# A change to a kernel

A Trainium2 kernel in raw Bass. Each change is traced through the code before it is run; then its result is given, and at the end why.

## The inputs

The reference program's inputs, by name, type and shape:

~~~text
L0_attn_x: float32 [2, 512, 256]
L0_attn_W_in: float32 [1312, 256]
L0_attn_conv_w: float32 [768, 4]
L0_attn_conv_b: float32 [768]
L0_attn_dt_bias: float32 [32]
L0_attn_A_log: float32 [32]
L0_attn_D: float32 [32]
L0_attn_norm_w: float32 [512]
L0_attn_W_out: float32 [256, 512]
L0_ffn_gate_w: float32 [256, 768]
L0_ffn_up_w: float32 [256, 768]
L0_ffn_down_w: float32 [768, 256]
L0_ffn_gate_scale: float32 [768]
L0_ffn_up_scale: float32 [768]
L0_ffn_down_scale: float32 [256]
~~~

## The kernel

This version passes the check below. Parts that the changes do not touch are left out, as marked.

~~~python
from contextlib import ExitStack
import concourse.bass as bass
from concourse import mybir
ALU = mybir.AluOpType
ACT = mybir.ActivationFunctionType
F32 = mybir.dt.float32
F32R = mybir.dt.float32r
BF16 = mybir.dt.bfloat16
U32 = mybir.dt.uint32
P = 128
LC = 64
NS = 128
HP = 16
LN_EPS = 1e-5
RMS_EPS = 1e-6
DT_MIN, DT_MAX = 0.001, 0.1
EXPONENT = 0x7F800000
E4M3_MIN_NORMAL = 2.0 ** -6
ROUND_TO_E4M3 = 1.5 * 2.0 ** 20
CONV_ORDER = (4, 5, 0, 1, 2, 3)
BANKS = [
    [("xn_0", 0), ("w_c0", 0), ("conv_3", 0), ("dtok", 1)] + [("xtok", n) for n in range(8)]
# ... lines 23 to 35 left out
def number_jobs():
    found = {}
    for k, users in enumerate(BANKS):
        before, fills = None, 0
        for job in users:
            fills += job[0] not in ("inter", "down")
            found[job] = k, before, fills
            before = job
    return found
def mamba_and_ffn_block(nc, x, w_in, conv_w, conv_b, dt_bias, a_log, d_skip, norm_w, w_out,
                        gate_w, up_w, down_w, gate_scale, up_scale, down_scale, out):
    NB, S, DIM = x.shape
    H = a_log.shape[0]
    HID = norm_w.shape[0]
    CONV = conv_w.shape[0]
    I = gate_w.shape[1]
    TAPS = conv_w.shape[1]
    NT = S // P
    NN = NB * NT
    NC = S // LC
    KT = DIM // P
    NM = HID // P
    NV = CONV // P
    NI = I // P
    NG = H // 2
    GM = NG // NM
    SH = S // 2
    NP = NI * 2 * NB
    Z_STEPS = (4, 5, 6, 7)
    BY_TANH = NP // 2
    JOB = number_jobs()
    with ExitStack() as ctx:
        def sb(name, shape, dt=F32):
            return ctx.enter_context(nc.sbuf_tensor(name, shape, dt))
        def sem(name):
            return ctx.enter_context(nc.semaphore(name))
        bank = [ctx.enter_context(nc.psum_tensor(f"bank{i}", [P, 512], F32)) for i in range(8)]
        cs_dram = nc.dram_tensor("cs_scratch", [NB, H, S], F32).ap()
# ... lines 74 to 88 left out
        half_gscale = sb("half_gscale", [P, NI])
        guscale = sb("guscale", [P, NI])
        w_hi = sb("w_hi", [P, KT, 2 * HID + 2 * NS + H], F32R)
        w_lo = sb("w_lo", [P, KT, 2 * HID + 2 * NS + H], F32R)
        woT = sb("woT", [P, NM, DIM])
        diag_d = sb("diag_d", [P, NM, P])
        gate_q = sb("gate_q", [P, KT, I], F32R)
        up_q = sb("up_q", [P, KT, I], F32R)
        down_q = sb("down_q", [P, NI, DIM], F32R)
        x_sb = sb("x_sb", [P, NN, DIM])
        stats = sb("stats", [P, NT, 6])
        meanvar = sb("meanvar", [P, NT, 2])
        var_eps = sb("var_eps", [P, NT])
        rstd = sb("rstd", [P, NT])
        shift = sb("shift", [P, NT])
        xn = sb("xn", [P, NT, DIM])
        xn_hi = sb("xn_hi", [P, NB, KT, S], F32R)
        xn_lo = sb("xn_lo", [P, NB, KT, S], F32R)
        xbc = sb("xbc", [P, NB, NV, S])
        sz = sb("sz", [P, NB, NM, S])
        dtA = sb("dtA", [P, S])
        csT = sb("csT", [H, S])
        dtok = sb("dtok", [P, NB, NT, H])
        rest1 = sb("rest1", [P, NT, H])
        da_hi = sb("da_hi", [P, NT, H], BF16)
        da_mid = sb("da_mid", [P, NT, H], BF16)
        da_lo = sb("da_lo", [P, NT, H], BF16)
        cs_s = sb("cs_s", [P, NB, NG, NC])
        decay_in = sb("decay_in", [P, NB, NT, H])
        decay_out = sb("decay_out", [P, NB, NT, H])
        decay_all = sb("decay_all", [P, NB, NC, H])
        cbm = sb("cbm", [P, 2, 2, LC])
        mix = sb("mix", [P, 3, NG, P])
        xdiag = sb("xdiag", [P, 2, 2, HID])
        xdt = sb("xdt", [P, 2, HID])
        xw = sb("xw", [P, 2, HID])
        btok = sb("btok", [P, 2, 2, NS])
        state = sb("state", [P, 3, HID])
        inter = sb("inter", [P, 2, HID])
        square = sb("square", [P, NM, P])
        sq2 = sb("sq2", [P, 2, P])
        sqsum = sb("sqsum", [P, P])
        ms = sb("ms", [P, 2])
        rrms = sb("rrms", [P, 2])
        fuse = sb("fuse", [P, 3, SH])
        fuse_hi = sb("fuse_hi", [P, 3, SH], F32R)
        fuse_lo = sb("fuse_lo", [P, 3, SH], F32R)
        ffn = sb("ffn", [P, 2, DIM])
        mix_flat = mix[:, :, :, :].rearrange("p n g t -> p (n g t)")
        w_nat = mix_flat[:, 0:10 * DIM].rearrange("p (r k) -> p r k", k=DIM)
        w_dt_nat = mix_flat[:, 10 * DIM:11 * DIM]
        wo_nat = mix_flat[:, 11 * DIM:11 * DIM + 2 * HID].rearrange("p (r k) -> p r k", k=HID)
        magic = [mix_flat[:, 11 * DIM + 2 * HID:11 * DIM + 2 * HID + KT * I],
                 xdiag[:, :, :, :].rearrange("p n e q -> p (n e q)")[:, 0:KT * I]]
        xbc_flat = xbc[:, 1, :, :].rearrange("p v t -> p (v t)")
        gate_nat = xbc_flat[:, 0:KT * I]
        up_nat = xbc_flat[:, KT * I:2 * KT * I]
        down_nat = sz[:, 1, :, :].rearrange("p m t -> p (m t)")[:, 0:KT * I]
        full = [sem(f"bank{i}_full") for i in range(8)]
        x_in = [sem(f"x_in{h}") for h in range(NN // 2)]
        w_a_in, w_b_in, w_c_in, w_out_in = sem("w_a_in"), sem("w_b_in"), sem("w_c_in"), sem("w_out_in")
        gate_in, up_in, down_in = sem("gate_in"), sem("up_in"), sem("down_in")
        front_params_in, norm_w_in, d_skip_in, scales_in = (
            sem(n) for n in ("front_params_in", "norm_w_in", "d_skip_in", "scales_in"))
        ident_zero, ident_ready = sem("ident_zero"), sem("ident_ready")
        masks_step, masks_ready = sem("masks_step"), sem("masks_ready")
        zeros_ready, half_ready = sem("zeros_ready"), sem("half_ready")
        stats_done, meanvar_done, var_ready, rstd_ready, xn_ready = (
            sem(n) for n in ("stats_done", "meanvar_done", "var_ready", "rstd_ready", "xn_ready"))
        shift_ready = sem("shift_ready")
        w_hi_ready, w_lo_ready, wo_ready = sem("w_hi_ready"), sem("w_lo_ready"), sem("wo_ready")
        expo_step, magic_ready, added, ffn_q_ready = (
            sem("expo_step"), sem("magic_ready"), sem("added"), sem("ffn_q_ready"))
        xn_hi_ready, xn_lo_ready = sem("xn_hi_ready"), sem("xn_lo_ready")
        dt_exp, dt_ln, dt_clipped, da_ready = sem("dt_exp"), sem("dt_ln"), sem("dt_clipped"), sem("da_ready")
        a_exp, a_neg = sem("a_exp"), sem("a_neg")
        dtok_ready, dtok_step, da_split = sem("dtok_ready"), sem("dtok_step"), sem("da_split")
        csT_ready, cs_stored, decays_ready, cs_s_ready = (
            sem(n) for n in ("csT_ready", "cs_stored", "decays_ready", "cs_s_ready"))
        cs_spread = [sem(f"cs_spread{i}") for i in range(3)]
        tap_done, tap_step, conv_done, silu_done, sz_ready = (
            sem(n) for n in ("tap_done", "tap_step", "conv_done", "silu_done", "sz_ready"))
        cbm_ready, xdt_ready, xdiag_ready, xw_ready, btok_ready, diag_ready = (
            sem(n) for n in ("cbm_ready", "xdt_ready", "xdiag_ready", "xw_ready", "btok_ready", "diag_ready"))
        state_scaled, state_ready, inter_done, inter_zero, inter_ready = (
            sem(n) for n in ("state_scaled", "state_ready", "inter_done", "inter_zero", "inter_ready"))
        seg_ready, seg_capped, seg_exp, mix_ready = (
            sem("seg_ready"), sem("seg_capped"), sem("seg_exp"), sem("mix_ready"))
        half_scales_ready, scales_ready, tanh_applied = (
            sem(n) for n in ("half_scales_ready", "scales_ready", "tanh_applied"))
# ... lines 179 to 184 left out
        def wait_filled(eng, name, n=0):
            k, _, fills = JOB[name, n]
            eng.wait_ge(full[k], fills)
            return bank[k]
        def bank_of(name, n=0):
            return bank[JOB[name, n][0]]
        def states_before(c):
            return c - c // NC
        def wait_states_made(eng, n):
            c = 2 * n + 1 if (2 * n + 1) % NC != NC - 1 else 2 * n
            eng.wait_ge(state_ready, states_before(c) + 1)
        def by_head(ap, shape):
            return ap.unsqueeze(2).broadcast_to(shape)
        def read_out(name, n):
            kind, _, i = name.rpartition("_")
            i = int(i) if i.isdigit() else 0
            return {
                "w": lambda: (w_lo_ready, 1 + ("b0", "b1", "a0", "a1", "c0", "c1").index(name[2:])),
                "wo": lambda: (wo_ready, 2 * i + 2),
# ... lines 204 to 213 left out
                "btcb": lambda: (cbm_ready, 4 * n + 4),
                "s": lambda: (state_ready, states_before(n) + 1),
                "inter": lambda: (inter_ready, n + 1),
                "y": lambda: (y_ready, n + 1),
# ... lines 218 to 221 left out
        def _(sp):
            w_rows = w_in[0:10 * P, :].rearrange("(r p) k -> p r k", p=P)
            def load_x(h):
                b, half = divmod(h, 2)
                sp.dma_start(x_sb[:, 2 * h:2 * h + 2, :],
                             x[b, half * SH:(half + 1) * SH, :].rearrange("(t p) k -> p t k", p=P)).then_inc(x_in[h], 16)
# ... lines 228 to 242 left out
            with nc.allow_non_contiguous_dma(reason="small parameters"):
                for m in range(NM):
                    sp.dma_start(dcol[:, m:m + 1], bass.AP(tensor=d_skip.tensor, offset=m * (P // HP),
                                                           ap=[[1, P // HP], [0, HP], [1, 1]])).then_inc(d_skip_in, 16)
                sp.dma_start(gscale[:, :], gate_scale.rearrange("(m p) -> p m", p=P)).then_inc(scales_in, 16)
                sp.dma_start(uscale[:, :], up_scale.rearrange("(m p) -> p m", p=P)).then_inc(scales_in, 16)
                sp.dma_start(dscale[:, :], down_scale.partition_broadcast(P)).then_inc(scales_in, 16)
            def store_cs(b):
                sp.wait_ge(csT_ready, b + 1)
                sp.dma_start(cs_dram[b], csT[:, :]).then_inc(cs_stored, 16)
            def spread_cs(n):
# ... lines 254 to 263 left out
                for j in range(2):
                    src = bass.AP(tensor=cs_dram.tensor, offset=(b * H + j) * S + t * P,
                                  ap=[[0, LC], [2 * S, NG], [1, P]])
                    sp.dma_start(mix[j * LC:(j + 1) * LC, n % 3, :, :], src).then_inc(cs_spread[n % 3], 16)
            def store(n):
                b, t = divmod(n, NT)
                sp.wait_ge(res_ready, n + 1)
                sp.dma_start(out[b, t * P:(t + 1) * P, :], x_sb[:, n, :]).then_inc(stored, 16)
# ... lines 272 to 274 left out
            store_cs(1)
            for n in range(3, NN):
                spread_cs(n)
                if n >= 5:
                    store(n - 5)
            for n in range(NN - 5, NN):
                store(n)
            sp.wait_ge(stored, 16 * NN)
        @block.gpsimd
        def _(pool):
# ... lines 285 to 297 left out
            def reciprocal_std(b):
                pool.wait_ge(var_ready, b + 1)
                pool.wait_ge(half_ready, 1)
                pool.tensor_tensor(rstd[:, :], var_eps[:, :], minus_half[:, :], ALU.pow).then_inc(rstd_ready, 1)
            def round_weights(i, nat, q, arrived):
                pool.wait_ge(magic_ready, i + 1)
                pool.wait_ge(arrived, 16)
                pool.tensor_tensor(nat, nat, magic[i % 2], ALU.add).then_inc(added, 1)
                pool.wait_ge(added, i + 1)
                pool.tensor_tensor(q[:, :, :].rearrange("p k i -> p (k i)"), nat, magic[i % 2],
                                   ALU.subtract).then_inc(ffn_q_ready, 1)
            def segments(n, parts=(0, 1)):
                b, t = divmod(n, NT)
                pool.wait_ge(cs_spread[n % 3], 32 * (n // 3 + 1))
                pool.wait_ge(cs_s_ready, 4 * (b + 1))
                for part in parts:
                    gs = slice(part * NG // 2, (part + 1) * NG // 2)
                    seg = mix[:, n % 3, gs, :].rearrange("p g (e l) -> p g e l", l=LC)
                    at_s = cs_s[:, b, gs, 2 * t:2 * t + 2]
                    pool.tensor_tensor(seg, at_s.unsqueeze(3).broadcast_to([P, NG // 2, 2, LC]), seg,
                                       ALU.subtract).then_inc(seg_ready, 1)
            def decayed_x(n):
                b, t = divmod(n, NT)
                pool.wait_ge(decays_ready, 3 * (b + 1))
                pool.wait_ge(xdt_ready, n + 1)
                if n >= 2:
                    wait_states_made(pool, n - 2)
                pool.tensor_tensor(xw[:, n % 2, :].rearrange("p (h q) -> p h q", q=HP),
                                   xdt[:, n % 2, :].rearrange("p (h q) -> p h q", q=HP),
                                   by_head(decay_out[:, b, t, :], [P, H, HP]), ALU.mult).then_inc(xw_ready, 1)
            def fuse_low(k):
                pool.wait_ge(hi_ready, k + 1)
                if k >= 3:
                    pool.wait_ge(down_done, k - 2)
                pool.tensor_tensor(fuse_lo[:, k % 3, :], fuse[:, k % 3, :], fuse_hi[:, k % 3, :].bitcast(F32),
                                   ALU.subtract).then_inc(lo_ready, 1)
            def add_ffn(n):
                pool.wait_ge(ffn_out, n + 1)
                pool.tensor_tensor(x_sb[:, n, :], x_sb[:, n, :], ffn[:, n % 2, :], ALU.add).then_inc(ffn_added, 1)
            def sum_squares(n):
                pool.wait_ge(square_ready, n + 1)
                pool.tensor_tensor(sq2[:, :, :], square[:, 0:2, :], square[:, 2:4, :], ALU.add).then_inc(sq2_ready, 1)
                pool.wait_ge(sq2_ready, n + 1)
                if n:
                    wait_filled(pool, "out", n - 1)
                pool.tensor_tensor(sqsum[:, :], sq2[:, 0, :], sq2[:, 1, :], ALU.add).then_inc(sqsum_ready, 1)
            def reciprocal_rms(n):
                pool.wait_ge(ms_ready, n + 1)
                pool.tensor_tensor(rrms[:, n % 2:n % 2 + 1], ms[:, n % 2:n % 2 + 1], minus_half[:, 0:1],
                                   ALU.pow).then_inc(rrms_ready, 1)
            def zero_inter(b):
                if b:
                    wait_filled(pool, "y", b * NT - 2)
                pool.memset(inter[0:LC, b * NT % 2, :], 0.0).then_inc(inter_zero, 1)
            reciprocal_std(0)
            round_weights(0, gate_nat, gate_q, gate_in)
            reciprocal_std(1)
            round_weights(1, up_nat, up_q, up_in)
            round_weights(2, down_nat, down_q, down_in)
            pool.memset(xdiag[:, :, :, :], 0.0).then_inc(zeros_ready, 1)
            pool.memset(btok[:, :, :, :], 0.0).then_inc(zeros_ready, 1)
            zero_inter(0)
            for j in range(NP // 2):
                fuse_low(j)
                if j == NI + 1:
                    add_ffn(0)
                    add_ffn(1)
                if j in (NI - 1, NI):
                    segments(0, (j - NI + 1,))
                if j == NI + 2:
                    decayed_x(0)
                if j in (NI + 3, NI + 4):
                    segments(1, (j - NI - 3,))
            fuse_low(NP // 2)
            fuse_low(NP // 2 + 1)
            for n in range(NN + 1):
                k = NP // 2 + 2 * n
                if 0 < n < NN:
                    sum_squares(n - 1)
                if n == 0:
                    decayed_x(1)
                if k + 2 < NP:
                    fuse_low(k + 2)
                if 0 < n < NN - 1:
                    decayed_x(n + 1)
                if n:
                    reciprocal_rms(n - 1)
                if k + 3 < NP:
                    fuse_low(k + 3)
                if n + 2 < NN:
                    segments(n + 2)
                if n == NT - 1:
                    zero_inter(1)
                if n == 1:
                    add_ffn(2)
                    add_ffn(3)
                if n == 3:
                    add_ffn(4)
                    add_ffn(5)
                if n == 6:
                    add_ffn(6)
                    add_ffn(7)
        @block.tensor
        def _(pe):
            def claim(name, n=0):
                k, before, _ = JOB[name, n]
                if before:
                    pe.wait_ge(*read_out(*before))
                return bank[k]
            def fill(name, n=0):
                return full[JOB[name, n][0]]
            def turn(dst, src, n):
                return pe.transpose(dst, src, ident[0:n, 0:n])
            def turn_w_in(name, arrived, count, blocks):
                pe.wait_ge(arrived, count)
                for k in range(KT):
                    to = claim(f"{name}{k}")
                    for n, r in enumerate(blocks):
                        rows = P if r < 10 else H
                        src = w_nat[:, r, k * P:(k + 1) * P] if r < 10 else w_dt_nat[0:H, k * P:(k + 1) * P]
                        last = turn(to[:, n * P:n * P + rows], src, rows)
                    last.then_inc(fill(f"{name}{k}"), 1)
            def turn_w_out():
                pe.wait_ge(w_out_in, 16)
                for n in range(2):
                    to = claim(f"wo_{n}")
                    for i in range(2):
                        for r in range(2):
                            m = 2 * n + i
                            last = turn(to[:, i * DIM + r * P:i * DIM + (r + 1) * P],
                                        wo_nat[:, r, m * P:(m + 1) * P], P)
                    last.then_inc(fill(f"wo_{n}"), 1)
            def turn_xn(b):
                for k in range(KT):
                    to = claim(f"xn_{k}", b)
                    for t in range(NT):
                        pe.wait_ge(xn_ready, b * NT + t + 1)
                        last = turn(to[:, t * P:(t + 1) * P], xn[:, t, k * P:(k + 1) * P], P)
                    last.then_inc(fill(f"xn_{k}", b), 1)
            def in_projection(name, b, col):
                to = claim(name, b)
                ops = [(w, a, k) for w, a in ((w_hi, xn_hi), (w_lo, xn_hi), (w_hi, xn_lo)) for k in range(KT)]
                for n, (w, a, k) in enumerate(ops):
                    last = pe.matmul(to[:, :], w[:, k, col:col + P], a[:, b, k, :],
                                     start=(n == 0), stop=(n == len(ops) - 1))
                last.then_inc(fill(name, b), 1)
            parts = (da_hi, da_mid, da_lo)
            def sums_of_da(b):
# ... lines 446 to 448 left out
                for t in range(NT):
                    for n, part in enumerate(parts):
                        last = pe.matmul(to[0:H, t * P:(t + 1) * P], part[:, t, :], tri[:, :],
                                         start=(n == 0), stop=(n == 2))
                last.then_inc(fill("csT", b), 1)
                to = claim("cs", b)
                for t in range(NT):
                    for n, part in enumerate(parts):
                        pe.matmul(to[:, t * H:(t + 1) * H], tri[:, :], part[:, t, :], start=(n == 0), stop=(n == 2))
                for t in range(NT):
                    for n, part in enumerate(parts):
                        pe.matmul(to[:, P + t * H:P + (t + 1) * H], suffix[:, :], part[:, t, :],
                                  start=(n == 0), stop=(n == 2))
                for c in range(NC):
                    for n, part in enumerate(parts):
                        last = pe.matmul(to[:, 2 * P + c * H:2 * P + (c + 1) * H], whole[:, c % 2, :],
                                         part[:, c // 2, :], start=(n == 0), stop=(n == 2))
                last.then_inc(fill("cs", b), 1)
            def turn_dt(b):
                to = claim("dtok", b)
                pe.wait_ge(da_ready, b + 1)
                for t in range(NT):
                    last = pe.transpose(to[:, t * 2 * H:(t + 1) * 2 * H], dtA[2 * H:4 * H, t * P:(t + 1) * P],
                                        ident[2 * H:4 * H, 2 * H:4 * H])
                last.then_inc(fill("dtok", b), 1)
            def gate_up(k):
                h, i = divmod(k, NI)
                b, half = divmod(h, 2)
                if k == 0:
                    pe.wait_ge(ffn_q_ready, 2)
                to = claim("gu", k)
                for at, q in ((0, gate_q), (SH, up_q)):
                    for n, (part, kt) in enumerate([(part, kt) for kt in range(KT) for part in (xn_hi, xn_lo)]):
                        last = pe.matmul(to[:, at:at + SH], q[:, kt, i * P:(i + 1) * P],
                                         part[:, b, kt, half * SH:(half + 1) * SH],
                                         start=(n == 0), stop=(n == 2 * KT - 1))
                last.then_inc(fill("gu", k), 1)
            def down(k):
                h, i = divmod(k, NI)
                to = claim("down", h) if i == 0 else bank_of("down", h)
                if k == 0:
                    pe.wait_ge(ffn_q_ready, 3)
                pe.wait_ge(lo_ready, k + 1)
                for t in range(2):
                    for part in (fuse_hi, fuse_lo):
                        last = pe.matmul(to[:, t * DIM:(t + 1) * DIM], part[:, k % 3, t * P:(t + 1) * P],
                                         down_q[:, i, :], start=(i == 0 and t == 0 and part is fuse_hi),
                                         stop=(i == NI - 1 and part is fuse_lo), skip_group_check=True)
                last.then_inc(down_done, 1)
            def turn_tokens(n):
                b, t = divmod(n, NT)
                cols = slice(t * P, (t + 1) * P)
                to = claim("xtok", n)
                for m in range(NM):
                    last = turn(to[:, m * P:(m + 1) * P], xbc[:, b, m, cols], P)
                last.then_inc(fill("xtok", n), 1)
                to = claim("btcb", n)
                turn(to[:, 0:P], xbc[:, b, 4, cols], P)
                pe.matmul(to[:, P:2 * P], xbc[:, b, 4, cols], xbc[:, b, 5, cols],
                          start=True, stop=True).then_inc(fill("btcb", n), 1)
            def chunk_state(c):
                n, e = divmod(c, 2)
                to = claim("s", c)
                if e == 0:
                    pe.wait_ge(btok_ready, 2 * n + 2)
                    pe.wait_ge(xw_ready, n + 1)
                pe.matmul(to[:, :], btok[:, n % 2, e, :], xw[:, n % 2, :], start=True,
                          stop=True).then_inc(fill("s", c), 1)
            def from_states(n):
                b, t = divmod(n, NT)
                to = claim("inter", n)
                for e in range(2):
                    if t or e:
                        c = 2 * n + e
                        pe.wait_ge(state_ready, states_before(c))
                        at = t * P + e * LC
                        pe.matmul(to[e * LC:(e + 1) * LC, :], xbc[:, b, 5, at:at + LC], state[:, c % 3, :],
                                  start=True, stop=True).then_inc(inter_done, 1)
            def within_chunks(n):
# ... lines 528 to 535 left out
                for m in range(NM):
                    if m % 2 == 0:
                        pe.wait_ge(mix_ready, 2 * n + m // 2 + 1)
                    for e in range(2):
                        for i in range(GM):
# ... lines 541 to 551 left out
            def out_projection(n):
# ... lines 553 to 557 left out
                for m in range(NM):
                    if n == NN - 1 and m == NM // 2:
                        sum_of_last_squares()
                    last = pe.matmul(to[:, 0:DIM], sz[:, b, m, t * P:(t + 1) * P], woT[:, m, :], start=(m == 0),
                                     stop=(m == NM - 1), skip_group_check=True)
                if n == NN - 1:
                    last.then_inc(fill("out", n), 1)
            def sum_of_last_squares():
                to = claim("squares", NN - 1)
                pe.wait_ge(square_ready, NN)
                for m in range(NM):
                    last = pe.matmul(to[:, DIM:DIM + 1], square[:, m, :], ones[:, :], start=(m == 0),
                                     stop=(m == NM - 1))
                last.then_inc(fill("squares", NN - 1), 1)
            def sum_of_squares(n):
                pe.wait_ge(sqsum_ready, n + 1)
                pe.matmul(bank_of("out", n)[:, DIM:DIM + 1], sqsum[:, :], ones[:, :], start=False, stop=True,
                          skip_group_check=True).then_inc(fill("out", n), 1)
            def convolved(n, b):
                i = CONV_ORDER[n]
                in_projection(f"conv_{i}", b, HID + i * P)
            def dt_projection(b):
                in_projection("dt", b, 2 * HID + 2 * NS + H - P)
            pe.wait_ge(ident_ready, 1)
            turn_w_in("w_b", w_b_in, 32, (8, 9, 10))
# ... lines 583 to 627 left out
            down(NP // 2 - 1)
            for n in range(NN):
                k = NP // 2 + 2 * n
                chunk_state(2 * n)
                if n and n + 1 < NN:
                    if n + 1 == NT:
                        pe.wait_ge(silu_done, 2 * NV)
# ... lines 635 to 650 left out
                within_chunks(n)
            out_projection(NN - 1)
        @block.scalar
        def _(act):
# ... lines 655 to 662 left out
            def weights_high(name, col, width):
                for k in range(KT):
                    src = wait_filled(act, f"{name}{k}")
                    act.activation(w_hi[:, k, col:col + width], src[:, 0:width], ACT.Copy).then_inc(w_hi_ready, 1)
            def xn_high(b):
                for k in range(KT):
                    src = wait_filled(act, f"xn_{k}", b)
                    act.activation(xn_hi[:, b, k, :], src[:, :], ACT.Copy).then_inc(xn_hi_ready, 1)
            def layer_norm():
                act.wait_ge(shift_ready, 1)
                wait_filled(act, "xn_1", 0)
                for t in range(NT):
                    act.activation(xn[:, t, :], x_sb[:, NT + t, :], ACT.Identity, bias=shift[:, t:t + 1],
                                   scale=rstd[:, t:t + 1]).then_inc(xn_ready, 1)
            def softplus(b, between=lambda: None):
                src = wait_filled(act, "dt", b)
                if b:
                    wait_filled(act, "dtok", b - 1)
                act.activation(dtA[3 * H:4 * H, :], src[3 * H:4 * H, :], ACT.Exp,
                               bias=heads[3 * H:4 * H, 0:1]).then_inc(dt_exp, 1)
                between()
                act.wait_ge(dt_exp, b + 1)
                act.activation(dtA[3 * H:4 * H, :], dtA[3 * H:4 * H, :], ACT.Ln, bias=1.0).then_inc(dt_ln, 1)
            def last_tap(n, b):
                i = CONV_ORDER[n]
                src = wait_filled(act, f"conv_{i}", b)
                if b and n == 0:
                    act.wait_ge(ffn_q_ready, 2)
                act.activation(xbc[:, b, i, :], src[:, :], ACT.Identity, bias=convb[:, i:i + 1],
                               scale=convw[:, i, TAPS - 1:TAPS]).then_inc(tap_done, 1)
            def w_out_normed():
                act.wait_ge(norm_w_in, 16)
                for m in range(NM):
                    src = wait_filled(act, f"wo_{m // 2}")
                    act.activation(woT[:, m, :], src[:, (m % 2) * DIM:(m % 2 + 1) * DIM], ACT.Copy,
                                   scale=normw[:, m:m + 1]).then_inc(wo_ready, 1)
            def diagonals():
                act.wait_ge(d_skip_in, 16 * NM)
                for m in range(NM):
                    act.activation(diag_d[:, m, :], ident[:, :], ACT.Copy, scale=dcol[:, m:m + 1]).then_inc(diag_ready, 1)
            def cs_by_head(b):
                src = wait_filled(act, "csT", b)
                if b:
                    act.wait_ge(cs_stored, 16 * b)
                act.activation(csT[:, :], src[0:H, :], ACT.Copy).then_inc(csT_ready, 1)
            def decays(b):
                src = wait_filled(act, "cs", b)
                act.activation(decay_in[:, b, :, :], src[:, 0:P].rearrange("p (t h) -> p t h", h=H),
                               ACT.Exp).then_inc(decays_ready, 1)
                act.activation(decay_out[:, b, :, :], src[:, P:2 * P].rearrange("p (t h) -> p t h", h=H),
                               ACT.Exp).then_inc(decays_ready, 1)
                act.activation(decay_all[:, b, :, :], src[:, 2 * P:4 * P].rearrange("p (c h) -> p c h", h=H),
                               ACT.Exp).then_inc(decays_ready, 1)
            def silu_conv(n, b):
                i = CONV_ORDER[n]
                act.wait_ge(conv_done, b * NV + n + 1)
                act.activation(xbc[:, b, i, :], xbc[:, b, i, :], ACT.Silu).then_inc(silu_done, 1)
            def silu_z(i, b):
                src = wait_filled(act, f"z_{i}", b)
                if b and i == 0:
                    act.wait_ge(ffn_q_ready, 3)
                act.activation(sz[:, b, i, :], src[:, :], ACT.Silu).then_inc(sz_ready, 1)
            def gate(k):
                i = k % NI
                src = wait_filled(act, "gu", k)
                if k >= 3:
                    act.wait_ge(lo_ready, k - 2)
                if k < BY_TANH:
                    act.activation(fuse[:, k % 3, :], src[:, 0:SH], ACT.Silu,
                                   scale=gscale[:, i:i + 1]).then_inc(gate_ready, 1)
                else:
                    if k == BY_TANH:
                        act.wait_ge(half_scales_ready, 1)
                    act.activation(fuse[:, k % 3, :], src[:, 0:SH], ACT.Tanh,
                                   scale=half_gscale[:, i:i + 1]).then_inc(gate_ready, 1)
            def fuse_high(k):
                act.wait_ge(fuse_ready, k + 1)
                if k >= 3:
                    act.wait_ge(down_done, k - 2)
                act.activation(fuse_hi[:, k % 3, :], fuse[:, k % 3, :], ACT.Copy).then_inc(hi_ready, 1)
            def b_tokens(n):
                src = wait_filled(act, "btcb", n)
                act.wait_ge(zeros_ready, 2)
                if n >= 2:
                    wait_states_made(act, n - 2)
                for e in range(2):
                    rows = slice(e * LC, (e + 1) * LC)
                    act.activation(btok[rows, n % 2, e, :], src[rows, 0:P], ACT.Copy).then_inc(btok_ready, 1)
            def spread_x(n):
                act.wait_ge(xdt_ready, n + 1)
                act.wait_ge(zeros_ready, 2)
                if n >= 2:
                    wait_filled(act, "y", n - 2)
                pick = lambda ap: ap.rearrange("p (g j q) -> p g j q", j=2, q=HP)
                for e in range(2):
                    for j in range(2):
                        act.activation(pick(xdiag[j * LC:(j + 1) * LC, n % 2, e, :])[:, :, j, :],
                                       pick(xdt[e * LC:(e + 1) * LC, n % 2, :])[:, :, j, :],
                                       ACT.Copy).then_inc(xdiag_ready, 1)
            def cap_segments(n, part):
                seg = mix[:, n % 3, part * NG // 2:(part + 1) * NG // 2, :]
                act.wait_ge(seg_ready, 2 * n + part + 1)
                act.activation(seg, seg, ACT.Relu).then_inc(seg_capped, 1)
            def exp_segments(n, part):
                seg = mix[:, n % 3, part * NG // 2:(part + 1) * NG // 2, :]
                act.wait_ge(seg_capped, 2 * n + part + 1)
                act.activation(seg, seg, ACT.Exp, scale=-1.0).then_inc(seg_exp, 1)
            def squares(n):
                b, t = divmod(n, NT)
                act.wait_ge(y_ready, n + 1)
                if n:
                    act.wait_ge(sq2_ready, n)
                act.activation(square[:, :, :], sz[:, b, :, t * P:(t + 1) * P], ACT.Square).then_inc(square_ready, 1)
            weights_high("w_b", HID + 512, 2 * P + H)
            xn_high(0)
            act.wait_ge(front_params_in, 4 * 16)
            act.activation(heads[3 * H:4 * H, 2:3], heads[3 * H:4 * H, 1:2], ACT.Exp).then_inc(a_exp, 1)
            weights_high("w_a", HID, 512)
            softplus(0)
            last_tap(0, 0)
            last_tap(1, 0)
            w_out_normed()
            last_tap(2, 0)
            weights_high("w_c", 0, 512)
            last_tap(3, 0)
            last_tap(4, 0)
            layer_norm()
            last_tap(5, 0)
            xn_high(1)
            cs_by_head(0)
            decays(0)
            softplus(1)
            silu_conv(0, 0)
            silu_conv(1, 0)
            for i in range(NM):
                silu_z(i, 0)
            act.wait_ge(scales_in, 3 * 16)
            gate(0)
            gate(1)
            last_tap(0, 1)
            silu_conv(2, 0)
            silu_conv(3, 0)
            fuse_high(0)
            fuse_high(1)
# ... lines 807 to 809 left out
            for j in range(NP // 2):
# ... lines 811 to 828 left out
                if j == NV:
                    b_tokens(0)
            for n in range(NN):
                k = NP // 2 + 2 * n
                if n:
# ... lines 834 to 836 left out
                if n == 0:
# ... lines 838 to 840 left out
                    exp_segments(0, 1)
                if n + 1 < NN:
                    b_tokens(n + 1)
                if k + 2 < NP:
                    fuse_high(k + 2)
                if n == 0:
                    gate(k + 3)
                    cap_segments(n + 1, 0)
                    exp_segments(n + 1, 0)
                if n + 1 < NN:
                    spread_x(n + 1)
                if n and k + 3 < NP:
                    gate(k + 3)
                if k + 3 < NP:
                    fuse_high(k + 3)
                if n + 1 < NN:
                    for part in range(n == 0, 2):
                        cap_segments(n + 1, part)
                        exp_segments(n + 1, part)
            squares(NN - 1)
        @block.vector
        def _(dve):
            def masks():
                dve.wait_ge(masks_step, 5)
                dve.memset(whole[0:LC, 0, :], 1.0).then_inc(masks_ready, 1)
                dve.memset(whole[LC:P, 1, :], 1.0).then_inc(masks_ready, 1)
                dve.memset(tri[0:LC, LC:P], 0.0).then_inc(masks_ready, 1)
                dve.memset(suffix[LC:P, 0:LC], 0.0).then_inc(masks_ready, 1)
                for e in range(2):
                    dve.tensor_copy(causal[e * LC:(e + 1) * LC, :],
                                    tri[e * LC:(e + 1) * LC, e * LC:(e + 1) * LC]).then_inc(masks_ready, 1)
                dve.memset(ones[:, :], 1.0).then_inc(masks_ready, 1)
            def layer_norm_stats(b):
                for t in range(NT):
                    if t % 2 == 0:
                        dve.wait_ge(x_in[2 * b + t // 2], 16)
                    if b and t == 0:
                        dve.wait_ge(xn_ready, NT * b)
                    dve.bn_stats(stats[:, t, :], x_sb[:, b * NT + t, :]).then_inc(stats_done, 1)
                for t in range(NT):
                    dve.wait_ge(stats_done, b * NT + t + 1)
                    dve.bn_aggr(meanvar[:, t, :], stats[:, t, :]).then_inc(meanvar_done, 1)
                dve.wait_ge(meanvar_done, NT * (b + 1))
                dve.tensor_scalar(var_eps[:, :], meanvar[:, :, 1], LN_EPS, None, ALU.add).then_inc(var_ready, 1)
            def layer_norm(b):
                dve.wait_ge(rstd_ready, b + 1)
                if b:
                    wait_filled(dve, "xn_1", b - 1)
                for t in range(NT):
                    dve.tensor_scalar(xn[:, t, :], x_sb[:, b * NT + t, :], meanvar[:, t, 0:1], rstd[:, t:t + 1],
                                      ALU.subtract, ALU.mult).then_inc(xn_ready, 1)
            def minus_mean(b):
                dve.wait_ge(rstd_ready, b + 1)
                dve.scalar_tensor_tensor(out=shift[:, :], in0=meanvar[:, :, 0], scalar=-1.0, in1=rstd[:, :],
                                         op0=ALU.mult, op1=ALU.mult).then_inc(shift_ready, 1)
            def weights_low(name, n, col, width):
                for k in range(KT):
                    src = wait_filled(dve, f"{name}{k}")
                    dve.wait_ge(w_hi_ready, n + k + 1)
                    dve.tensor_tensor(w_lo[:, k, col:col + width], src[:, 0:width],
                                      w_hi[:, k, col:col + width].bitcast(F32),
                                      ALU.subtract).then_inc(w_lo_ready, 1)
            def magic_numbers(i, nat, arrived):
                dve.wait_ge(arrived, 16)
                if i >= 2:
                    dve.wait_ge(ffn_q_ready, i - 1)
                dve.tensor_scalar(magic[i % 2].bitcast(U32), nat.bitcast(U32), EXPONENT, None,
                                  ALU.bitwise_and).then_inc(expo_step, 1)
                dve.wait_ge(expo_step, i + 1)
                dve.tensor_scalar(magic[i % 2], magic[i % 2], E4M3_MIN_NORMAL, ROUND_TO_E4M3, ALU.max,
                                  ALU.mult).then_inc(magic_ready, 1)
            def xn_low(b):
                for k in range(KT):
                    src = wait_filled(dve, f"xn_{k}", b)
                    dve.wait_ge(xn_hi_ready, b * KT + k + 1)
                    dve.tensor_tensor(xn_lo[:, b, k, :], src[:, :], xn_hi[:, b, k, :].bitcast(F32),
                                      ALU.subtract).then_inc(xn_lo_ready, 1)
            def time_steps(b):
                dve.wait_ge(dt_ln, b + 1)
                dt = dtA[3 * H:4 * H, :]
                dve.tensor_scalar(dt, dt, DT_MIN, DT_MAX, ALU.max, ALU.min).then_inc(dt_clipped, 1)
                dve.wait_ge(dt_clipped, b + 1)
                dve.tensor_scalar(dtA[2 * H:3 * H, :], dt, heads[3 * H:4 * H, 3:4], None,
                                  ALU.mult).then_inc(da_ready, 1)
            def other_taps(*ns, b):
                for k in range(1, TAPS):
                    for at, n in enumerate(ns):
# ... lines 928 to 934 left out
                        dve.scalar_tensor_tensor(out=xbc[:, b, i, k:S], in0=src[:, 0:S - k],
                                                 scalar=convw[:, i, TAPS - 1 - k:TAPS - k], in1=xbc[:, b, i, k:S],
                                                 op0=ALU.mult, op1=ALU.add).then_inc(done, 1)
            def split_da(b):
                src = wait_filled(dve, "dtok", b)[:, 0:NT * 2 * H].rearrange("p (t h) -> p t h", h=2 * H)
# ... lines 940 to 950 left out
            def chunk_sums(b):
                src = bank_of("cs", b)
                dve.wait_ge(decays_ready, 3 * (b + 1))
                for j in range(2):
                    for e in range(2):
                        rows = slice(e * LC, (e + 1) * LC)
                        pick = lambda ap: ap.rearrange("p t (g j) -> p t g j", j=2)[:, :, :, j]
                        dve.tensor_copy(
                            cs_s[j * LC:(j + 1) * LC, b, :, e:NC:2].rearrange("p g t -> p t g"),
                            pick(src[rows, 0:P].rearrange("p (t h) -> p t h", t=NT))).then_inc(cs_s_ready, 1)
            def x_times_dt(n):
                b, t = divmod(n, NT)
                src = wait_filled(dve, "xtok", n)
                dve.wait_ge(dtok_ready, b + 1)
                if n >= 2:
                    dve.wait_ge(xdiag_ready, 4 * n - 4)
                    dve.wait_ge(xw_ready, n - 1)
                dve.tensor_tensor(xdt[:, n % 2, :].rearrange("p (h q) -> p h q", q=HP),
                                  src[:, :].rearrange("p (h q) -> p h q", q=HP),
                                  by_head(dtok[:, b, t, :], [P, H, HP]), ALU.mult).then_inc(xdt_ready, 1)
            def masked_cb(n):
                dve.wait_ge(masks_ready, 7)
                dve.wait_ge(btok_ready, 2 * n + 2)
                src = bank_of("btcb", n)
                for e in range(2):
                    rows = slice(e * LC, (e + 1) * LC)
                    for j in range(2):
                        dve.tensor_tensor(cbm[j * LC:(j + 1) * LC, n % 2, e, :],
                                          src[rows, P + e * LC:P + (e + 1) * LC], causal[rows, :],
                                          ALU.mult).then_inc(cbm_ready, 1)
            def next_state(c):
                first = c % NC == 0
                b = c // NC
                src = wait_filled(dve, "s", c)
                new = state[:, (c + 1) % 3, :]
                n = states_before(c)
                if n >= 3:
                    dve.wait_ge(inter_done, n - 2)
                if first:
                    dve.tensor_copy(new, src[:, :]).then_inc(state_ready, 1)
                else:
                    dve.wait_ge(state_ready, n)
                    dve.tensor_tensor(new.rearrange("p (h q) -> p h q", q=HP),
                                      state[:, c % 3, :].rearrange("p (h q) -> p h q", q=HP),
                                      by_head(decay_all[:, b, c % NC, :], [P, H, HP]), ALU.mult).then_inc(state_scaled, 1)
                    dve.wait_ge(state_scaled, n - b)
                    dve.tensor_tensor(new, new, src[:, :], ALU.add).then_inc(state_ready, 1)
            def scale_inter(n):
                b, t = divmod(n, NT)
                if n >= 2:
                    wait_filled(dve, "y", n - 2)
                if t == 0:
                    dve.wait_ge(inter_zero, b + 1)
                dve.wait_ge(inter_done, states_before(2 * n + 1))
                rows = slice(LC if t == 0 else 0, P)
                count = P - rows.start
                src = bank_of("inter", n)
                dve.tensor_tensor(inter[rows, n % 2, :].rearrange("p (h q) -> p h q", q=HP),
                                  src[rows, :].rearrange("p (h q) -> p h q", q=HP),
                                  by_head(decay_in[rows, b, t, :], [count, H, HP]), ALU.mult).then_inc(inter_ready, 1)
            def ffn_scales():
                dve.wait_ge(scales_in, 3 * 16)
                dve.tensor_scalar(half_gscale[:, :], gscale[:, :], 0.5, None, ALU.mult).then_inc(half_scales_ready, 1)
                dve.wait_ge(half_scales_ready, 1)
                dve.tensor_tensor(guscale[:, :], half_gscale[:, :], uscale[:, :], ALU.mult).then_inc(scales_ready, 1)
            def fuse_up(k):
                src = bank_of("gu", k)
                scale = uscale
                dve.wait_ge(gate_ready, k + 1)
                if k >= BY_TANH:
                    scale = guscale
                    dve.scalar_tensor_tensor(out=fuse[:, k % 3, :], in0=fuse[:, k % 3, :], scalar=1.0,
                                             in1=src[:, 0:SH], op0=ALU.add, op1=ALU.mult).then_inc(tanh_applied, 1)
                    dve.wait_ge(tanh_applied, k - BY_TANH + 1)
                    dve.wait_ge(scales_ready, 1)
                dve.scalar_tensor_tensor(out=fuse[:, k % 3, :], in0=src[:, SH:2 * SH], scalar=scale[:, k % NI:k % NI + 1],
                                         in1=fuse[:, k % 3, :], op0=ALU.mult, op1=ALU.mult).then_inc(fuse_ready, 1)
            def spread_x(n):
                dve.wait_ge(xdt_ready, n + 1)
                dve.wait_ge(zeros_ready, 2)
                pick = lambda ap: ap.rearrange("p (g j q) -> p g j q", j=2, q=HP)
                for e in range(2):
                    for j in range(2):
                        dve.tensor_copy(pick(xdiag[j * LC:(j + 1) * LC, n % 2, e, :])[:, :, j, :],
                                        pick(xdt[e * LC:(e + 1) * LC, n % 2, :])[:, :, j, :]).then_inc(xdiag_ready, 1)
            def mix_tile(n, part):
                if part == 0:
                    dve.wait_ge(cbm_ready, 4 * n + 4)
                dve.wait_ge(seg_exp, 2 * n + part + 1)
                seg = mix[:, n % 3, part * NG // 2:(part + 1) * NG // 2, :]
                cb = cbm[:, n % 2, :, :].rearrange("p e l -> p (e l)")
                dve.tensor_tensor(seg, seg, cb.unsqueeze(1).broadcast_to([P, NG // 2, P]),
                                  ALU.mult).then_inc(mix_ready, 1)
            def gated(n):
                b, t = divmod(n, NT)
                cols = slice(t * P, (t + 1) * P)
                src = wait_filled(dve, "y", n)
                dve.wait_ge(sz_ready, NM * (b + 1))
                dve.tensor_tensor(sz[:, b, :, cols], src[:, :].rearrange("p (m l) -> p m l", m=NM), sz[:, b, :, cols],
                                  ALU.mult).then_inc(y_ready, 1)
            def ffn_result(h):
                src = wait_filled_down(h)
                for t in range(2):
                    n = 2 * h + t
                    if n >= 2:
                        dve.wait_ge(ffn_added, n - 1)
                    dve.tensor_tensor(ffn[:, n % 2, :], src[:, t * DIM:(t + 1) * DIM], dscale[:, :],
                                      ALU.mult).then_inc(ffn_out, 1)
            def wait_filled_down(h):
                dve.wait_ge(down_done, NI * (h + 1))
                return bank_of("down", h)
            def mean_square(n):
                src = wait_filled(dve, "out" if n < NN - 1 else "squares", n)
                if n >= 2:
                    dve.wait_ge(rrms_ready, n - 1)
                dve.tensor_scalar(ms[:, n % 2:n % 2 + 1], src[:, DIM:DIM + 1], 1.0 / HID, RMS_EPS, ALU.mult,
                                  ALU.add).then_inc(ms_ready, 1)
            def result(n):
                dve.wait_ge(rrms_ready, n + 1)
                dve.wait_ge(ffn_added, n + 1)
                src = wait_filled(dve, "out", n)
                dve.scalar_tensor_tensor(out=x_sb[:, n, :], in0=src[:, 0:DIM], scalar=rrms[:, n % 2:n % 2 + 1],
                                         in1=x_sb[:, n, :], op0=ALU.mult, op1=ALU.add).then_inc(res_ready, 1)
            layer_norm_stats(0)
            layer_norm(0)
            masks()
            weights_low("w_b", 0, HID + 512, 2 * P + H)
            xn_low(0)
            dve.wait_ge(a_exp, 1)
            dve.tensor_scalar(heads[3 * H:4 * H, 3:4], heads[3 * H:4 * H, 2:3], -1.0, None,
                              ALU.mult).then_inc(a_neg, 1)
            magic_numbers(0, gate_nat, gate_in)
            weights_low("w_a", 2, HID, 512)
            dve.wait_ge(a_neg, 1)
            magic_numbers(1, up_nat, up_in)
# ... lines 1086 to 1104 left out
            for j in range(NP // 2):
# ... lines 1106 to 1116 left out
                if j == NV + 1:
                    spread_x(0)
            for n in range(NN):
                k = NP // 2 + 2 * n
                if n:
# ... lines 1122 to 1130 left out
                if n == 0:
# ... lines 1132 to 1134 left out
                    mix_tile(0, 1)
                if n + 1 < NN:
                    x_times_dt(n + 1)
                    masked_cb(n + 1)
# ... lines 1139 to 1146 left out
                if n:
                    scale_inter(n)
                    result(n - 1)
            gated(NN - 1)
            mean_square(NN - 1)
            result(NN - 1)
_INS = ['L0_attn_x', 'L0_attn_W_in', 'L0_attn_conv_w', 'L0_attn_conv_b', 'L0_attn_dt_bias', 'L0_attn_A_log',
        'L0_attn_D', 'L0_attn_norm_w', 'L0_attn_W_out', 'L0_ffn_gate_w', 'L0_ffn_up_w', 'L0_ffn_down_w',
        'L0_ffn_gate_scale', 'L0_ffn_up_scale', 'L0_ffn_down_scale']
def kernel(**inputs):
# ... lines 1157 to 1162 left out
    for name in _INS:
        a = _np.ascontiguousarray(inputs[name])
        arrays[f"in_{name}"] = a
        args.append(nc.dram_tensor(f"in_{name}", a.shape, _mybir.dt.from_np(a.dtype), kind="ExternalInput").ap())
    shape = inputs['L0_attn_x'].shape
    args.append(nc.dram_tensor("out_0", shape, _mybir.dt.float32, kind="ExternalOutput").ap())
    mamba_and_ffn_block(nc, *args)
    r = _run(nc, [arrays], core_ids=[0])
    return r.results[0]["out_0"]
~~~

## The check

Each version is built for the chip and then run in the instruction-level simulator with its race detector on. The run must end, and the outputs must be finite and agree with the reference within bounds. A version can fail by a data race, a semaphore race, a deadlock, NaN or inf, wrong values, a read of memory that it has not written, or a refusal by the build. The simulator fills memory that was never written with NaN and refuses most reads of bytes that still belong to an earlier tile.

## Change 1, to the kernel above

~~~diff
--- before.py
+++ after.py
@@ -761,11 +761,10 @@
                                        ACT.Copy).then_inc(xdiag_ready, 1)
             def cap_segments(n, part):
                 seg = mix[:, n % 3, part * NG // 2:(part + 1) * NG // 2, :]
-                act.wait_ge(seg_ready, 2 * n + part + 1)
-                act.activation(seg, seg, ACT.Relu).then_inc(seg_capped, 1)
+                pass
             def exp_segments(n, part):
                 seg = mix[:, n % 3, part * NG // 2:(part + 1) * NG // 2, :]
-                act.wait_ge(seg_capped, 2 * n + part + 1)
+                act.wait_ge(seg_ready, 2 * n + part + 1)
                 act.activation(seg, seg, ACT.Exp, scale=-1.0).then_inc(seg_exp, 1)
             def squares(n):
                 b, t = divmod(n, NT)
@@ -1039,8 +1038,8 @@
                 dve.wait_ge(seg_exp, 2 * n + part + 1)
                 seg = mix[:, n % 3, part * NG // 2:(part + 1) * NG // 2, :]
                 cb = cbm[:, n % 2, :, :].rearrange("p e l -> p (e l)")
-                dve.tensor_tensor(seg, seg, cb.unsqueeze(1).broadcast_to([P, NG // 2, P]),
-                                  ALU.mult).then_inc(mix_ready, 1)
+                dve.scalar_tensor_tensor(out=seg, in0=seg, scalar=1.0, in1=cb.unsqueeze(1).broadcast_to([P, NG // 2, P]),
+                                         op0=ALU.min, op1=ALU.mult).then_inc(mix_ready, 1)
             def gated(n):
                 b, t = divmod(n, NT)
                 cols = slice(t * P, (t + 1) * P)
~~~

### Trace

1. Hunks, in order.
 - `cap_segments`: loses its wait on `seg_ready`, the in-place Relu on `mix` slot `n % 3`, and the increment of `seg_capped`; `pass` remains.
 - `exp_segments`: waits on `seg_ready` at `2 * n + part + 1` where it waited on `seg_capped`.
 - `mix_tile`: `tensor_tensor` multiply becomes `scalar_tensor_tensor`, min with 1.0 and then multiply by `cbm`; same output `seg`, same `mix_ready` increment.

2. Does the Exp still follow its producer? The GpSimd writes `seg` with `ALU.subtract).then_inc(seg_ready, 1)`, once per part. For n=0 the parts come in two calls, giving 1 and 2. For n=1, again two calls: 3 and 4. For n=4, one call gives 9 and 10; for n=7, 15 and 16. The Exp waits for 1 and 2 at n=0, 9 and 10 at n=4, 15 and 16 at n=7. Only GpSimd instructions raise `seg_ready`. Could part 1 finish on the cores and satisfy part 0's threshold early? Each core takes its share of the instructions in turn, and the Trainium skill's GPSIMD page says that an instruction completes only when all eight cores are done. Part 1 cannot complete on a core before that core's share of part 0, so the thresholds keep their meaning. The wait moved intact from the Relu to the Exp.

3. Does anything hang on the missing `seg_capped`? In the printed lines its only wait was in `exp_segments`, now replaced. `read_out` is partly left out; a use of `seg_capped` there cannot be checked. The printed calls to `cap_segments` become empty, and `exp_segments` still increments `seg_exp` once per part, to 16 in all. `mix_tile` waits for `2 * n + part + 1`, so no count falls short.

4. Did the removed Relu order anything else? It was an ACT read and write between the Pool write and the Exp on the same bytes. The chain is now Pool write, `seg_ready`, Exp, `seg_exp`, DVE, `mix_ready`, PE. Each link is a wait on a completion increment. Slot reuse by the DMA into `mix[..., n % 3, ...]` has its waits in the part of `spread_cs` left out; the final writer and reader of the slot remain the DVE and the PE, whose increments are unchanged. No new access is unordered.

5. Is the new DVE instruction legal? `H` is 32 since `dtA` uses rows up to `4 * H` of 128, so `NG` is 16 and `seg` is [128, 8, 128]. `cb` is [128, 128], broadcast with step 0 to [128, 8, 128], as the old instruction had it. Both inputs are fp32 in SBUF starting at partition 0, and the scalar is an immediate. The vector page's warning about inputs in different quadrants does not arise. The output coincides with in0 element for element, so there is no shifted overlap. `scalar_tensor_tensor` is already issued on this engine with immediates.

6. Is the arithmetic the same? `segments` forms cs[s] - cs[l]. `heads` column 3 is minus an Exp, so cs falls with position. For l >= s the difference is nonnegative up to rounding, exp(-d) is at most about 1, and min leaves it or trims rounding. For l < s the difference is negative: Relu gave 0 and Exp gave 1; now Exp gives a value above 1 and min gives 1. In both versions min(exp(-d), 1) equals exp(-max(d, 0)) up to table error. The product with the causal `cbm` is then 0 in those places.

7. Can the Exp overflow? dt is clipped to `DT_MAX` 0.1 and the chunk is 64 long, so the exponent is at most 63 * 0.1 * A = 6.3 A. fp32 overflows above about 88.7, needing A of about 14 with dt held near its cap. The range of `a_log` is not fixed by the printed code. A finite large value is harmless.

8. If an element is inf, does NaN follow? The order is op0 first: min(inf, 1.0) = 1, then 1 * 0 = 0. The inf times 0 that would make NaN is never formed, because the min precedes the mask. An inf would stand in `mix` only between Exp and the min. The remaining exposure is a check that objects to that intermediate; it depends on the input values and is not established.

9. Weighing: synchronization closes, the operands are legal, and the values agree. The riskiest new access is the DVE read of uncapped exponentials, closed by `op0=ALU.min, op1=ALU.mult` after `dve.wait_ge(seg_exp, ...)`. The forecast is a pass, with an intermediate inf as the main doubt.

Verdict before the run: it passes the check (chance of passing: 64 in 100).

### Result

The version produced NaN or inf.

~~~text
NonfiniteError: dt.float32@mix_set:[[6144, 128], [1, 1024]]_acted has 55202 nonfinite elements, 42.11578369140625%
~~~

## Trying a fix

Step 8 found this fault, on step 7's condition: `NonfiniteError` names the Exp's output in `mix`, one part of 1024 columns on 128 partitions, 55202 of 131072 elements. The cap must precede the Exp; `segments` can supply it without restoring the ScalarE Relu.

~~~diff
--- before.py
+++ after.py
@@ -315,4 +315,7 @@
                     seg = mix[:, n % 3, gs, :].rearrange("p g (e l) -> p g e l", l=LC)
                     at_s = cs_s[:, b, gs, 2 * t:2 * t + 2]
+                    pool.tensor_tensor(seg, at_s.unsqueeze(3).broadcast_to([P, NG // 2, 2, LC]), seg,
+                                       ALU.min).then_inc(seg_capped, 1)
+                    pool.wait_ge(seg_capped, 2 * n + part + 1)
                     pool.tensor_tensor(seg, at_s.unsqueeze(3).broadcast_to([P, NG // 2, 2, LC]), seg,
                                        ALU.subtract).then_inc(seg_ready, 1)
~~~

Subtracting min(cs[l], cs[s]) from cs[s] gives max(cs[s] - cs[l], 0), the old Relu's value, so the Exp stays at about 1 or below. `seg_capped` counts 1 to 16 and orders the two Pool instructions; `seg_ready` keeps its counts. The remaining risks are `ALU.min` on GpSimd, not issued there in the printed lines, and the three-dimensional `scalar_tensor_tensor` in `mix_tile`, which the first failure may have hidden. Both are elementwise forms, so a pass is likely. Chance of passing: 87 in 100.

The patched version was refused by the build.

~~~text
AssertionError: tensor_tensor on nc.gpsimd: min with in0 dt.float32, in1 dt.float32 and out dt.float32 has no Pool-engine datapath: with a floating-point out the Pool engine runs only pow, or add, subtract and mult on floating-point inputs (neuron-cc: NCC_IBIR766 "the Pool engine only supports pow/add/subtract/mult for float TensorTensor", or NCC_IXCG966 / NCC_IXCG083 when in0 is a 32- or 64-bit integer); use nc.vector.tensor_tensor
  line 1171, in kernel: mamba_and_ffn_block(nc, *args)
  line 283, in mamba_and_ffn_block: @block.gpsimd
  line 369, in _: segments(0, (j - NI + 1,))
  line 317, in segments: pool.tensor_tensor(seg, at_s.unsqueeze(3).broadcast_to([P, NG // 2, 2, LC]), seg,
~~~

### A second try, on top of the first

The run does not contradict the first cause: the patch fell short because the build refused it before simulation. The message points at the first `segments` call and the added `ALU.min`: with a floating-point out, `tensor_tensor` on `nc.gpsimd` runs only pow, or add, subtract and mult on floating-point inputs. The Exp still needs bounded input, now by a permitted operation. Only places with l < s can have a large negative difference, and `masked_cb` already multiplies those by zero in `causal`, which the DVE copies from the diagonal blocks of `tri`. Multiplying the finite difference by `causal` before the Exp makes it 0 there and leaves the other places alone; the min in `mix_tile` still trims their rounding. A cap on the DVE would make the Exp depend on partly left-out DVE order.

~~~diff
--- before.py
+++ after.py
@@ -316,8 +316,10 @@
                     at_s = cs_s[:, b, gs, 2 * t:2 * t + 2]
                     pool.tensor_tensor(seg, at_s.unsqueeze(3).broadcast_to([P, NG // 2, 2, LC]), seg,
-                                       ALU.min).then_inc(seg_capped, 1)
+                                       ALU.subtract).then_inc(seg_capped, 1)
+                    pool.wait_ge(masks_ready, 7)
                     pool.wait_ge(seg_capped, 2 * n + part + 1)
-                    pool.tensor_tensor(seg, at_s.unsqueeze(3).broadcast_to([P, NG // 2, 2, LC]), seg,
-                                       ALU.subtract).then_inc(seg_ready, 1)
+                    flat = mix[:, n % 3, gs, :].rearrange("p g (e l) -> p (g e) l", l=LC)
+                    pool.tensor_tensor(flat, flat, causal[:, :].unsqueeze(1).broadcast_to([P, NG, LC]),
+                                       ALU.mult).then_inc(seg_ready, 1)
             def decayed_x(n):
                 b, t = divmod(n, NT)
~~~

Subtract and mult are both named as permitted, and the Exp now sees 0 where it overflowed. `seg_capped` runs from 1 to 16 and orders the two Pool instructions; `masks()` raises `masks_ready` seven times, well before `segments(0)`. A half slot has 8 groups of two 64-column blocks, hence `[P, NG, LC]` with `NG` 16. The left-out dtype of `causal` and the DVE form in `mix_tile`, not yet shown to finish, remain the doubts. Chance of passing: 85 in 100.

The patched version passed the check.

The pass confirms that masking the difference before the Exp cures the overflow; the patched version was not run on a chip. The ScalarE Relu stays removed, and the min stays in `mix_tile`. In exchange GpSimd gains one multiply and two waits per part. That `causal` is zero where l < s rests on left-out lines that fill `tri`; the agreeing values support it.

## Why change 1 failed

The deciding rule is the stated check, which lists NaN or inf among its failures; the run shows that this covers what an activation writes to `mix`, not only the outputs. Before the change, `act.activation(seg, seg, ACT.Relu)` kept the scaled argument of the Exp at or below 0.

On a chip likely only the checker objects: a min that takes an inf to 1 leaves no inf times 0 for the mask.

The trace in hindsight. Step 8 went wrong in its weighing: "The remaining exposure is a check that objects to that intermediate; it depends on the input values and is not established." The overflow and its place had been found, but the first half deserved less doubt: the check lists "NaN or inf" as a failure of its own, beside its demand that the outputs be finite. Step 7 holds: its bound of about 14 (88.7 / 6.3) is right, and nothing printed limits exp(`a_log`).

Step 6's equality holds for the final value, not for what `mix` holds between the two instructions. Step 5's derivation of `H` as 32 was loose: rows up to `4 * H` within 128 only bound it; the message's 6144 = 3 * 16 * 128 confirms it. Step 9 inherited step 8's discount. The pass of the patched version bears out step 5 on the new DVE instruction, which it keeps.

To carry over. When a clamp moves from the argument of an Exp to its result, bound the argument over the masked positions too, and count a stored inf as a failure if the check covers intermediates, even where a later min hides it.
